# A change to a kernel

A Trainium2 kernel in raw Bass. Each change is traced through the code before it is run; then its result is given, and at the end why.

## The inputs

From the reference program:

~~~python
kernel_name = 'mk_decoder_postln_d1_seqx_r8_4365b9'
~~~

The reference program's inputs, by name, type and shape:

~~~text
x: float32 [8, 128, 128]
ctx_1024: float32 [8, 77, 128]
L0_attn_w_qkv: float32 [128, 3072]
L0_attn_w_conv: float32 [16, 1, 13, 1]
L0_attn_w_fc: float32 [1024, 128]
L0_attn_b_fc: float32 [128]
L0_ffn_gate_w: float32 [128, 8]
L0_ffn_w1: float32 [8, 128, 512]
L0_ffn_b1: float32 [8, 512]
L0_ffn_w2: float32 [8, 512, 128]
L0_ffn_b2: float32 [8, 128]
~~~

## The kernel

This version passes the check below. Parts that the changes do not touch are left out, as marked.

~~~python
from contextlib import ExitStack
import concourse.bass as bass
from concourse import mybir
F32 = mybir.dt.float32
U32 = mybir.dt.uint32
ALU = mybir.AluOpType
ACT = mybir.ActivationFunctionType
AX_X = mybir.AxisListType.X
P = 128
B, N, D = 8, 128, 128
H, DH = 16, 64
M = 32
L = N // M
ITERS = 6
K = 13
S = 77
E, F = 8, 512
FK = F // P
PAIRS = H // 2
HG = H // 4
GROUPS = B * HG
CH = 4
GC = GROUPS // CH
NB = B * N // P + E - 1
EPS = 1e-5
BANK = 512
def cubic_factors():
    r = 4.0
    for _ in range(60):
        r -= (((r - 7) * r + 15) * r - 13) / ((3 * r - 14) * r + 15)
    return r, r - 7, 13 / r
ROOT, QB, QA = cubic_factors()
def program(nc, x, ctx_in, w_qkv, w_conv, w_fc, b_fc, gate_w, w1, b1, w2, b2, out):
    ctx = ExitStack()
    with ctx:
        def sb(name, shape, dtype=F32):
            return ctx.enter_context(nc.sbuf_tensor(name, shape, dtype))
        def sem(name):
            return ctx.enter_context(nc.semaphore(name))
        bank = [ctx.enter_context(nc.psum_tensor(f"bank{i}", [P, BANK], F32)) for i in range(8)]
        ident = sb("ident", [P, P])
        eye_a = sb("eye_a", [P, M])
        ones = sb("ones", [1, P])
# ... lines 44 to 47 left out
        WT = sb("WT", [P, 3, PAIRS, D])
        wfc = sb("wfc", [P, PAIRS, D])
        NV = sb("NV", [P, H, D])
        qkl = sb("qkl", [P, PAIRS, 2, B * M])
        GG = sb("GG", [P, B, 2, H, M])
        A1 = sb("A1", [P, B, H, M])
        E3 = sb("E3", [P, B, HG, N])
        E3T = sb("E3T", [P, 2, BANK])
        YT = sb("YT", [P, 2, BANK])
        A2 = sb("A2", [P, GROUPS, M])
        A2T = sb("A2T", [P, GROUPS, M])
        V = sb("V", [P, GROUPS, 2, M])
        MM = sb("MM", [P, GROUPS, 2, M])
        GB = sb("GB", [P, GROUPS, M])
        Tt = sb("Tt", [P, H, N])
        taps = sb("taps", [H, K])
        tapr = sb("tapr", [H, 2 * P - 1])
        ctxn = sb("ctxn", [S, B, D])
        ctxT = sb("ctxT", [P, B, S])
# ... lines 67 to 70 left out
        b1n = sb("b1n", [E * FK, P])
        b1T = sb("b1T", [P, E * FK])
# ... lines 73 to 75 left out
        before = sb("before", [P, P])
# ... lines 77 to 84 left out
        CC = gg_flat[:, 0:4096].rearrange("p (b h m) -> p b h m", b=B, h=H)
        U = gg_flat[:, 4096:8192].rearrange("p (b g d) -> p b g d", b=B, g=HG)
        CT = A1[:].rearrange("p b h m -> p (b h m)").rearrange("p (b g n) -> p b g n", b=B, g=HG)
        xTr = GB[:].rearrange("p g m -> p (g m)").rearrange("p (b n) -> p b n", b=B)
        R = E3
# ... lines 90 to 106 left out
        Pd = qkl[:].rearrange("p a w c -> p (a w c)").rearrange("p (g c) -> p g c", g=GROUPS)
        Qd = WT[:].rearrange("p w a d -> p (w a d)").rearrange("p (s g c) -> p s g c", s=3, g=GC)
        in_x, in_wq, in_wk, in_wv = sem("in_x"), sem("in_wq"), sem("in_wk"), sem("in_wv")
        in_wfc, in_ctx, in_taps, in_bfc = sem("in_wfc"), sem("in_ctx"), sem("in_taps"), sem("in_bfc")
        in_ffn, in_b1, taps_out, in_T = sem("in_ffn"), sem("in_b1"), sem("taps_out"), sem("in_T")
        out_done = sem("out_done")
        zero_done, ident_ready, const_ready = sem("zero_done"), sem("ident_ready"), sem("const_ready")
        taps_zero, taps_rev, taps_ready, xb_ready = (sem("taps_zero"), sem("taps_rev"), sem("taps_ready"),
                                                     sem("xb_ready"))
        ve, ac = sem("vector_step"), sem("scalar_step")
# ... lines 117 to 122 left out
        GG_mm, GG_even, GG_odd = sem("GG_mm"), sem("GG_even"), sem("GG_odd")
        peak_ready, peak_mm, cinv_ready, c_mm, c_ready = (sem("peak_ready"), sem("peak_mm"), sem("cinv_ready"),
                                                          sem("c_mm"), sem("c_ready"))
        P0_mm, P0_ready = sem("P0_mm"), sem("P0_ready")
        ctxT_mm, ctxT_ready, b1T_mm, b1T_ready = sem("ctxT_mm"), sem("ctxT_ready"), sem("b1T_mm"), sem("b1T_ready")
        NV_mm, NV_ready = sem("NV_mm"), sem("NV_ready")
        sim1_mm, sim1_shift, exp1_done, rsum1, A1_ready = (sem("sim1_mm"), sem("sim1_shift"), sem("exp1_done"),
                                                           sem("rsum1"), sem("A1_ready"))
        sim3_mm, max3_ready, exp3_done, rsum3, attn3_ready = (sem("sim3_mm"), sem("max3_ready"), sem("exp3_done"),
                                                              sem("rsum3"), sem("attn3_ready"))
        E3T_mm, E3T_ready, YT_mm, YT_ready = sem("E3T_mm"), sem("E3T_ready"), sem("YT_mm"), sem("YT_ready")
        R_mm, R_ready = sem("R_mm"), sem("R_ready")
        C_mm, C_even, C_odd = sem("C_mm"), sem("C_even"), sem("C_odd")
        CT_mm, CT_even, CT_odd = sem("CT_mm"), sem("CT_even"), sem("CT_odd")
        PV_mm, MQ_ready, QM_mm, V_ready = sem("PV_mm"), sem("MQ_ready"), sem("QM_mm"), sem("V_ready")
        U_mm, U_even, U_odd = sem("U_mm"), sem("U_even"), sem("U_odd")
        Pd_zero, Qd_zero = sem("Pd_zero"), sem("Qd_zero")
# ... lines 140 to 156 left out
        padded = nc.dram_tensor("padded_taps", (H, 2 * P - 1), F32)
        xs_dram = nc.dram_tensor("sorted_tokens", (NB * P, D), F32)
        ys_dram = nc.dram_tensor("sorted_outputs", (NB * P, D), F32)
# ... lines 160 to 170 left out
        def stat(name, lo=0, n=None):
            a, k = cols[name]
            return st[:, a + lo:a + lo + (k if n is None else n)]
        steps = ITERS * CH
        def v_count(k):
            return 5 * (k + 1) if k < steps - CH else 5 * (steps - CH) + 4 * (k + 1 - (steps - CH))
        def slot_rows(t):
            return t.ap().rearrange("(j p) d -> p j d", p=P)
        def quad(q):
            return slice(M * q, M * (q + 1))
# ... lines 181 to 214 left out
        def _(pool):
# ... lines 216 to 240 left out
            nc.gpsimd.tensor_scalar(tapr[:, P - 1:P], tapr[:, P - 1:P], 1.0, None, ALU.add).then_inc(taps_ready, 1)
            pool.wait_ge(ident_ready, 1)
            for q in range(4):
                eye = ident[quad(q), quad(q)]
                nc.gpsimd.tensor_scalar(eye_a[quad(q), :], eye, QA, None, ALU.mult).then_inc(const_ready, 1)
            pool.wait_ge(const_ready, 1 + E + 4)
            pool.wait_ge(xT_ready, 2)
            nc.gpsimd.tensor_copy(xTr, xT[:].rearrange("p (b n) -> p b n", b=B)[:, :, ::-1]).then_inc(xTr_ready, 1)
            pool.wait_ge(in_bfc, 16)
            nc.gpsimd.tensor_tensor(xb[:], x_sb[:], bfc[:].unsqueeze(1).broadcast_to([P, B, D]), ALU.add
                                    ).then_inc(xb_ready, 1)
            pool.wait_ge(GG_mm, H)
            nc.gpsimd.memset(Pd, 0.0).then_inc(Pd_zero, 1)
            pool.wait_ge(NV_mm, 2)
            nc.gpsimd.memset(Qd, 0.0).then_inc(Qd_zero, 1)
            for b in range(B):
                pool.wait_ge(rsum3, b + 1)
                nc.gpsimd.tensor_tensor(E3[:, b], E3[:, b], stat("r3", HG * b, HG).unsqueeze(2)
                                        .broadcast_to([P, HG, N]), ALU.mult).then_inc(attn3_ready, 1)
                pool.wait_ge(rsum1, b + 1)
                nc.gpsimd.tensor_tensor(A1[:, b], A1[:, b], stat("rs1", H * b, H).unsqueeze(2)
                                        .broadcast_to([P, H, M]), ALU.mult).then_inc(A1_ready, 1)
            pool.wait_ge(QM_mm, steps)
            nc.gpsimd.memset(xs, 0.0).then_inc(xs_zero, 1)
            pool.wait_ge(x2_ready, B)
            pool.wait_ge(xs_cleared, 16)
            pool.wait_ge(slot_ready, 1)
            for b in range(B):
                nc.gpsimd.indirect_dma_start(out=xs_dram.ap(), out_offset=bass.IndirectOffsetOnAxis(slot_u[:, b:b + 1], 0),
                                             in_=x2[:, b, :], in_offset=None).then_inc(xs_sent, 16)
            pool.wait_ge(ys_sent, 16 * NB)
            for b in range(B):
                nc.gpsimd.indirect_dma_start(out=yg[:, b, :], out_offset=None, in_=ys_dram.ap(),
# ... lines 274 to 276 left out
        def _(pe):
# ... lines 278 to 309 left out
            for h in range(H):
                if h < 2:
                    pe.wait_ge(sim2_shift, h + 1)
                if h >= 8:
                    pe.wait_ge(GG_even if h % 2 == 0 else GG_odd, (h - 8) // 2 + 1)
                k = slice(DH * (h % 2), DH * (h % 2) + DH)
                mm(bank[(2 + h) % 8][:, 0:256], WT[k, 0, h // 2, :], qkl[k, h // 2, 1, :], start=True, stop=True)
                mm(bank[(2 + h) % 8][:, 256:512], WT[k, 1, h // 2, :], qkl[k, h // 2, 0, :],
                   start=True, stop=True).then_inc(GG_mm, 1)
            pe.wait_ge(in_wfc, 16)
            pe.wait_ge(GG_odd, 7)
            pe.wait_ge(GG_even, 8)
            for p in range(PAIRS):
                for w in range(2):
                    k = slice(DH * w, DH * w + DH)
                    c = P * (p % 4)
                    i = mm(bank[(5 + p // 4 + 2 * w) % 8][:, c:c + P], WT[k, 2, p, :], wfc[k, p, :],
                           start=True, stop=True)
                if p % 4 == 3:
                    i.then_inc(NV_mm, 1)
            pe.wait_ge(in_ctx, 16)
            pe.wait_ge(GG_odd, 8)
            pe.wait_ge(in_b1, 16)
            for b in range(B):
                i = tr(bank[1][:, S * (b % 4):S * (b % 4) + S], ctxn[:, b, :], ident[0:S, 0:S])
                if b == 3:
                    i.then_inc(ctxT_mm, 1)
                    pe.wait_ge(ctxT_ready, 1)
            i.then_inc(ctxT_mm, 1)
            pe.wait_ge(ctxT_ready, 2)
            tr(bank[1][:, 0:E * FK], b1n[:], ident[0:E * FK, 0:E * FK]).then_inc(b1T_mm, 1)
            pe.wait_ge(peak_ready, 1)
            for w in range(2):
                i = tr(bank[2][0:1, P * w:P * w + P], stat("peak", w, 1), ident[:])
            i.then_inc(peak_mm, 1)
            pe.wait_ge(const_ready, 1)
            pe.wait_ge(cinv_ready, 1)
            mm(bank[2][:, 256:257], ones[:], stat("cinv")[0:1, :], start=True, stop=True).then_inc(c_mm, 1)
            pe.wait_ge(A2T_ready, 1)
            for g in range(GROUPS):
                for q in range(4):
                    t = A2T[quad(q), g, :]
                    i = mm(bank[3 + g // 16][quad(q), M * (g % 16):M * (g % 16) + M], t, t, start=True, stop=True)
                if g % 16 == 15:
                    i.then_inc(P0_mm, 1)
            pe.wait_ge(b1T_ready, 1)
            pe.wait_ge(c_ready, 1)
            pe.wait_ge(NV_ready, 2)
            pe.wait_ge(P0_ready, 12)
            pe.wait_ge(xTr_ready, 1)
            for s in range(B + 5):
                if s < B:
                    if s >= 2:
                        pe.wait_ge(sim1_shift, s - 1)
                    mm(bank[1 + s % 2][:], xTr[:, s, :], GG[:, s, 0].rearrange("p h m -> p (h m)"),
                       start=True, stop=True).then_inc(sim1_mm, 1)
                    if s >= 2:
                        pe.wait_ge(exp3_done, HG * (s - 1))
                    for g in range(HG):
                        i = mm(bank[5 + s % 2][:, N * g:N * g + N], GG[:, s, 1, 4 * g:4 * g + 4].rearrange("p h m -> p (h m)"),
                               xT[:, N * s:N * s + N], start=True, stop=True)
                    i.then_inc(sim3_mm, 1)
                if 3 <= s < B + 3:
                    b = s - 3
                    pe.wait_ge(attn3_ready, b + 1)
                    if b >= 1:
# ... lines 376 to 379 left out
                if 4 <= s < B + 4:
                    b = s - 4
                    pe.wait_ge(E3T_ready, b + 1)
                    if b >= 1:
                        pe.wait_ge(YT_ready, b)
                    mm(bank[0][:], x_sb[:, b, :], E3T[:, b % 2, :], start=True, stop=True).then_inc(YT_mm, 1)
                if s >= 5:
                    b = s - 5
                    pe.wait_ge(YT_ready, b + 1)
                    if b >= 2:
                        pe.wait_ge(R_ready, b - 1)
                    for h in range(H):
                        i = mm(bank[3 + b % 2][quad(h % 4), P * (h // 4):P * (h // 4) + P],
                               YT[:, b % 2, M * h:M * h + M], NV[:, h, :], start=True, stop=True)
                    i.then_inc(R_mm, 1)
            pe.wait_ge(A1_ready, B)
            pe.wait_ge(in_T, 16)
            pe.wait_ge(R_ready, B)
            for p in range(PAIRS):
                for w in range(2):
                    i = mm(bank[p][:, 256 * w:256 * w + 256], Tt[:, 2 * p + w, :], A1[:, :, 2 * p + w, :],
                           start=True, stop=True)
                i.then_inc(C_mm, 1)
            pe.wait_ge(C_even, 4)
            pe.wait_ge(C_odd, 4)
            for b in range(B):
                for g in range(HG):
                    i = tr(bank[b][:, N * g:N * g + N], CC[:, b, 4 * g:4 * g + 4].rearrange("p h m -> p (h m)"), ident[:])
                i.then_inc(CT_mm, 1)
            pe.wait_ge(CT_even, 4)
            pe.wait_ge(CT_odd, 4)
            pe.wait_ge(const_ready, 1 + E + 4)
            for k in range(steps + 2):
                if k < steps:
                    c = k % CH
                    if k >= CH:
                        pe.wait_ge(V_ready, 5 * (k - CH + 1))
                    if k >= 2:
                        pe.wait_ge(MQ_ready, 5 * (k - 1))
# ... lines 419 to 422 left out
                if k >= 2:
# ... lines 424 to 426 left out
                    if j >= 2:
                        pe.wait_ge(V_ready, v_count(j - 2))
                    for g in range(GC):
                        i = mm(bank[2 + c % 2][:, 64 * g + M * last:64 * g + 64], Qd[:, j % 3, g, :],
                               MM[:, GC * c + g, 1 if last else 0:2, :], start=True, stop=True)
                    i.then_inc(QM_mm, 1)
            for b in range(B):
                if b % 2 == 0:
                    pe.wait_ge(V_ready, v_count(steps - CH + b // 2))
                if b >= 4:
                    pe.wait_ge(U_even if b % 2 == 0 else U_odd, (b - 4) // 2 + 1)
                for g in range(HG):
                    i = mm(bank[4 + b % 4][:, D * g:D * g + D], Pd[:, HG * b + g, :], R[:, b, g, :],
                           start=True, stop=True)
                i.then_inc(U_mm, 1)
            for b in range(B):
                pe.wait_ge(U_even if b % 2 == 0 else U_odd, b // 2 + 1)
                for g in range(HG):
                    i = mm(bank[b // 4][:, D * (b % 4):D * (b % 4) + D], CT[:, b, g, :], U[:, b, g, :],
                           start=(g == 0), stop=(g == HG - 1))
                if b % 4 == 3:
                    i.then_inc(attn_mm, 1)
# ... lines 449 to 529 left out
        def _(act):
# ... lines 531 to 534 left out
            for n in range(6):
                act.wait_ge(WT_mm, n + 1)
                nc.scalar.copy(WT[:, n // 2, 4 * (n % 2):4 * (n % 2) + 4, :],
                               bank[(4 + n) % 8][:].rearrange("p (a d) -> p a d", a=4)).then_inc(WT_ready, 1)
                if n in (1, 3):
                    i = n // 2
                    act.wait_ge(sim2_shift, i + 1)
                    nc.scalar.activation(A2[:, 16 * i:16 * i + 16], A2[:, 16 * i:16 * i + 16], ACT.Exp,
                                         scale=DH ** -0.5 / L / L).then_inc(sim2_exp, 1)
            for h in range(0, H, 2):
                act.wait_ge(GG_mm, h + 1)
                nc.scalar.copy(GG[:, :, :, h, :].rearrange("p b w m -> p w b m"),
                bank[(2 + h) % 8][:].rearrange("p (w b m) -> p w b m", w=2, b=B)).then_inc(GG_even, 1)
            for n in range(2):
                act.wait_ge(NV_mm, n + 1)
                for w in range(2):
                    i = nc.scalar.copy(NV[:, 8 * n + w:8 * n + 8:2, :],
                                       bank[(5 + n + 2 * w) % 8][:].rearrange("p (a d) -> p a d", a=4))
                    i.then_inc(NV_ready if w else ac, 1)
            for n in range(2):
                act.wait_ge(ctxT_mm, n + 1)
                nc.scalar.copy(ctxT[:, 4 * n:4 * n + 4, :], bank[1][:, 0:4 * S].rearrange("p (a s) -> p a s", a=4)
                               ).then_inc(ctxT_ready, 1)
            act.wait_ge(b1T_mm, 1)
            nc.scalar.copy(b1T[:], bank[1][:, 0:E * FK]).then_inc(b1T_ready, 1)
            act.wait_ge(c_ready, 1)
            for n in range(2):
                act.wait_ge(P0_mm, n + 1)
                nc.scalar.activation(V[:, 16 * n:16 * n + 16, 0, :], bank[3 + n][:].rearrange("p (g m) -> p g m", g=16),
                                     ACT.Copy, scale=stat("c")).then_inc(P0_ready, 1)
                for q in range(4):
                    if n == 0 and q == 0:
                        act.wait_ge(Pd_zero, 1)
                    nc.scalar.activation(Pd[quad(q), 16 * n:16 * n + 16, quad(q)],
                                         bank[3 + n][quad(q), :].rearrange("p (g m) -> p g m", g=16),
                                         ACT.Copy, scale=stat("c")[quad(q), :]).then_inc(P0_ready, 1)
                nc.scalar.activation(V[:, 16 * n:16 * n + 16, 1, :], A2[:, 16 * n:16 * n + 16], ACT.Copy,
                                     scale=stat("c")).then_inc(P0_ready, 1)
            for s in range(B + 5):
                if s < B:
                    act.wait_ge(sim1_shift, s + 1)
                    nc.scalar.activation(A1[:, s], A1[:, s], ACT.Exp, scale=DH ** -0.5 / L).then_inc(exp1_done, 1)
                    act.wait_ge(max3_ready, s + 1)
                    for g in range(HG):
                        nc.scalar.activation(E3[:, s, g, :], bank[5 + s % 2][:, N * g:N * g + N], ACT.Exp,
                                             bias=stat("nm3", HG * s + g, 1), scale=DH ** -0.5 / L,
                                             accum_out=stat("s3", HG * s + g, 1)).then_inc(exp3_done, 1)
                if 4 <= s < B + 4:
                    act.wait_ge(YT_mm, s - 3)
                    nc.scalar.copy(YT[:, (s - 4) % 2, :], bank[0][:]).then_inc(YT_ready, 1)
                if s >= 5:
                    b = s - 5
                    act.wait_ge(R_mm, b + 1)
                    nc.scalar.copy(R[:, b], bank[3 + b % 2][:].rearrange("p (g d) -> p g d", g=HG)).then_inc(R_ready, 1)
            for p in range(1, PAIRS, 2):
                act.wait_ge(C_mm, p + 1)
                nc.scalar.copy(CC[:, :, 2 * p:2 * p + 2].rearrange("p b h m -> p h b m"), bank[p][:].rearrange("p (h b m) -> p h b m", h=2, b=B)
                               ).then_inc(C_odd, 1)
            for b in range(1, B, 2):
                act.wait_ge(CT_mm, b + 1)
                nc.scalar.copy(CT[:, b], bank[b][:].rearrange("p (g n) -> p g n", g=HG)).then_inc(CT_odd, 1)
            for k in range(steps):
                c, last = k % CH, k >= steps - CH
                act.wait_ge(QM_mm, k + 1)
                if not last:
                    nc.scalar.mul(V[:, GC * c:GC * c + GC],
                                  bank[2 + c % 2][:].rearrange("p (g w m) -> p g w m", g=GC, w=2),
                                  0.25).then_inc(V_ready, 1)
                for q in range(4):
                    ps = bank[2 + c % 2][quad(q), :].rearrange("p (g w m) -> p g w m", g=GC, w=2)
                    nc.scalar.mul(Pd[quad(q), GC * c:GC * c + GC, quad(q)], ps[:, :, 1 if last else 0, :],
                                  0.25).then_inc(V_ready, 1)
            for b in range(1, B, 2):
                act.wait_ge(U_mm, b + 1)
                nc.scalar.copy(U[:, b], bank[4 + b % 4][:].rearrange("p (g d) -> p g d", g=HG)).then_inc(U_odd, 1)
            act.wait_ge(var_ready, 1)
            nc.scalar.activation(stat("sd"), stat("sd"), ACT.Sqrt).then_inc(std_ready, 1)
            for n in range(2):
                act.wait_ge(cs_mm, n + 1)
                nc.scalar.activation(gx[:, 4 * n:4 * n + 4, :], bank[2 + n][0:S, :].rearrange("p (b n) -> p b n", b=4),
                                     ACT.Gelu_apprx_tanh).then_inc(gx_ready, 1)
            act.wait_ge(var_ready, 2)
            nc.scalar.activation(stat("sd"), stat("sd"), ACT.Sqrt).then_inc(std_ready, 1)
            act.wait_ge(gate_shift, 1)
            nc.scalar.activation(stat("gp"), stat("gp"), ACT.Exp).then_inc(gate_exp, 1)
            act.wait_ge(expert_ready, 1)
            experts = [act.value_load(expert_u[0:1, j:j + 1], min_val=0, max_val=E - 1) for j in range(NB)]
            for j in range(NB):
# ... lines 623 to 631 left out
        def _(dve):
            v = nc.vector
            count = [0]
            def step(ins):
                ins.then_inc(ve, 1)
                count[0] += 1
            def settle():
                dve.wait_ge(ve, count[0])
# ... lines 640 to 670 left out
            step(v.tensor_reduce(stat("peak", 0, 1), stat("cs"), AX_X, ALU.max))
            v.tensor_reduce(stat("peak", 1, 1), stat("rows"), AX_X, ALU.max).then_inc(peak_ready, 1)
            for h in range(1, H, 2):
                dve.wait_ge(GG_mm, h + 1)
                v.tensor_copy(GG[:, :, :, h, :].rearrange("p b w m -> p w b m"),
                bank[(2 + h) % 8][:].rearrange("p (w b m) -> p w b m", w=2, b=B)).then_inc(GG_odd, 1)
            dve.wait_ge(peak_mm, 1)
            step(v.tensor_reduce(stat("pk")[0:1, :], bank[2][0:1, 0:256].rearrange("p (w n) -> p w n", w=2),
                                 AX_X, ALU.max))
            settle()
            step(v.tensor_tensor(stat("prod")[0:1, :], stat("pk", 0, 1)[0:1, :], stat("pk", 1, 1)[0:1, :], ALU.mult))
            settle()
            v.reciprocal(stat("cinv")[0:1, :], stat("prod")[0:1, :]).then_inc(cinv_ready, 1)
            dve.wait_ge(c_mm, 1)
            v.tensor_copy(stat("c"), bank[2][:, 256:257]).then_inc(c_ready, 1)
            for s in range(B + 3):
                if s < B:
                    ps = bank[1 + s % 2][:].rearrange("p (h m) -> p h m", h=H)
# ... lines 689 to 694 left out
                    v.tensor_tensor(A1[:, s], ps, stat("mx1", H * s, H).unsqueeze(2).broadcast_to([P, H, M]),
                                    ALU.subtract).then_inc(sim1_shift, 1)
                    v.tensor_scalar(stat("nm3", HG * s, HG), stat("nm3", HG * s, HG), -DH ** -0.5 / L, None,
                                    ALU.mult).then_inc(max3_ready, 1)
# ... lines 699 to 704 left out
                if 1 <= s < B + 1:
                    b = s - 1
                    dve.wait_ge(exp3_done, HG * (b + 1))
                    v.reciprocal(stat("r3", HG * b, HG), stat("s3", HG * b, HG)).then_inc(rsum3, 1)
                    dve.wait_ge(exp1_done, b + 1)
                    step(v.tensor_reduce(stat("rs1", H * b, H), A1[:, b], AX_X, ALU.add))
                    settle()
                    v.reciprocal(stat("rs1", H * b, H), stat("rs1", H * b, H)).then_inc(rsum1, 1)
            for p in range(0, PAIRS, 2):
                dve.wait_ge(C_mm, p + 1)
                v.tensor_copy(CC[:, :, 2 * p:2 * p + 2].rearrange("p b h m -> p h b m"), bank[p][:].rearrange("p (h b m) -> p h b m", h=2, b=B)
                              ).then_inc(C_even, 1)
            for b in range(0, B, 2):
                dve.wait_ge(CT_mm, b + 1)
                v.tensor_copy(CT[:, b], bank[b][:].rearrange("p (g n) -> p g n", g=HG)).then_inc(CT_even, 1)
            dve.wait_ge(Qd_zero, 1)
            dve.wait_ge(const_ready, 1 + E + 4)
            for k in range(steps):
                c = k % CH
                g = slice(GC * c, GC * c + GC)
                if k >= CH:
                    dve.wait_ge(V_ready, 5 * (k - CH) + 1)
                else:
                    dve.wait_ge(P0_ready, 6 * (c // 2 + 1))
                step(v.scalar_tensor_tensor(out=GB[:, g], in0=V[:, g, 0, :], scalar=QB,
                                            in1=eye_a[:].unsqueeze(1).broadcast_to([P, GC, M]),
                                            op0=ALU.mult, op1=ALU.add))
                dve.wait_ge(PV_mm, k + 1)
                ps = bank[c % 2][:].rearrange("p (g w m) -> p g w m", g=GC, w=2)
                v.scalar_tensor_tensor(out=MM[:, g].rearrange("p g w m -> p (g w m)"),
                                       in0=V[:, g].rearrange("p g w m -> p (g w m)"), scalar=ROOT,
                                       in1=bank[c % 2][:], op0=ALU.mult, op1=ALU.subtract).then_inc(MQ_ready, 1)
                settle()
                if k >= 3:
                    dve.wait_ge(QM_mm, k - 2)
                for q in range(4):
                    v.tensor_tensor(Qd[quad(q), k % 3, :, quad(q)], GB[quad(q), g], ps[quad(q), :, 0, :], ALU.add
                                    ).then_inc(MQ_ready, 1)
            for b in range(0, B, 2):
                dve.wait_ge(U_mm, b + 1)
                v.tensor_copy(U[:, b], bank[4 + b % 4][:].rearrange("p (g d) -> p g d", g=HG)).then_inc(U_even, 1)
            def layer_norm(n, src, dst, ready):
                settle()
                for b in range(B):
                    step(v.bn_stats(stat("bn", 6 * b, 6), src[:, b, :]))
                settle()
                for b in range(B):
                    step(v.bn_aggr(stat("mv", 2 * b, 2), stat("bn", 6 * b, 6)))
                settle()
                v.tensor_scalar(stat("sd"), stat("mv").rearrange("p (b w) -> p b w", w=2)[:, :, 1], EPS, None,
                                ALU.add).then_inc(var_ready, 1)
                dve.wait_ge(std_ready, n + 1)
                step(v.reciprocal(stat("rstd"), stat("sd")))
                settle()
                for b in range(B):
                    v.tensor_scalar(dst[:, b, :], src[:, b, :], stat("mv", 2 * b, 1), stat("rstd", b, 1),
                                    ALU.subtract, ALU.mult).then_inc(ready, 1)
            dve.wait_ge(xb_ready, 1)
            for n in range(2):
                dve.wait_ge(attn_mm, n + 1)
                step(v.tensor_tensor(y[:, 4 * n:4 * n + 4, :], xb[:, 4 * n:4 * n + 4, :],
                                     bank[n][:].rearrange("p (b d) -> p b d", b=4), ALU.add))
            layer_norm(0, y, x1, x1_ready)
            for n in range(2):
                dve.wait_ge(x1T_mm, n + 1)
# ... lines 770 to 868 left out
INS = ["x", "ctx_1024", "L0_attn_w_qkv", "L0_attn_w_conv", "L0_attn_w_fc", "L0_attn_b_fc", "L0_ffn_gate_w",
       "L0_ffn_w1", "L0_ffn_b1", "L0_ffn_w2", "L0_ffn_b2"]
def kernel(**inputs):
# ... lines 872 to 876 left out
    for name in INS:
        a = np.ascontiguousarray(inputs[name])
        arrays["in_" + name] = a
        args.append(nc.dram_tensor("in_" + name, a.shape, mybir.dt.from_np(a.dtype), kind="ExternalInput").ap())
    args.append(nc.dram_tensor("out_x", (B, N, D), F32, kind="ExternalOutput").ap())
# ... lines 882 to 885 left out
~~~

## The check

Each version is built for the chip and then run in the instruction-level simulator with its race detector on. The run must end, and the outputs must be finite and agree with the reference within bounds. A version can fail by a data race, a semaphore race, a deadlock, NaN or inf, wrong values, a read of memory that it has not written, or a refusal by the build. The simulator fills memory that was never written with NaN and refuses most reads of bytes that still belong to an earlier tile.

## Change 1, to the kernel above

~~~diff
--- before.py
+++ after.py
@@ -123,7 +123,7 @@
         GG_mm, GG_even, GG_odd = sem("GG_mm"), sem("GG_even"), sem("GG_odd")
         peak_ready, peak_mm, cinv_ready, c_mm, c_ready = (sem("peak_ready"), sem("peak_mm"), sem("cinv_ready"),
                                                           sem("c_mm"), sem("c_ready"))
-        P0_mm, P0_ready = sem("P0_mm"), sem("P0_ready")
+        P0_mm, P0_ready, W0_ready = sem("P0_mm"), sem("P0_ready"), sem("W0_ready")
         ctxT_mm, ctxT_ready, b1T_mm, b1T_ready = sem("ctxT_mm"), sem("ctxT_ready"), sem("b1T_mm"), sem("b1T_ready")
         NV_mm, NV_ready = sem("NV_mm"), sem("NV_ready")
         sim1_mm, sim1_shift, exp1_done, rsum1, A1_ready = (sem("sim1_mm"), sem("sim1_shift"), sem("exp1_done"),
@@ -251,8 +251,10 @@
                                     ).then_inc(xb_ready, 1)
             pool.wait_ge(GG_mm, H)
             nc.gpsimd.memset(Pd, 0.0).then_inc(Pd_zero, 1)
-            pool.wait_ge(NV_mm, 2)
-            nc.gpsimd.memset(Qd, 0.0).then_inc(Qd_zero, 1)
+            pool.wait_ge(c_ready, 1)
+            for n in range(2):
+                nc.gpsimd.tensor_scalar(V[:, 16 * n:16 * n + 16, 1, :], A2[:, 16 * n:16 * n + 16], stat("c"), None,
+                                        ALU.mult).then_inc(W0_ready, 1)
             for b in range(B):
                 pool.wait_ge(rsum3, b + 1)
                 nc.gpsimd.tensor_tensor(E3[:, b], E3[:, b], stat("r3", HG * b, HG).unsqueeze(2)
@@ -260,6 +262,8 @@
                 pool.wait_ge(rsum1, b + 1)
                 nc.gpsimd.tensor_tensor(A1[:, b], A1[:, b], stat("rs1", H * b, H).unsqueeze(2)
                                         .broadcast_to([P, H, M]), ALU.mult).then_inc(A1_ready, 1)
+            pool.wait_ge(NV_mm, 2)
+            nc.gpsimd.memset(Qd, 0.0).then_inc(Qd_zero, 1)
             pool.wait_ge(QM_mm, steps)
             nc.gpsimd.memset(xs, 0.0).then_inc(xs_zero, 1)
             pool.wait_ge(x2_ready, B)
@@ -316,46 +320,38 @@
                 mm(bank[(2 + h) % 8][:, 0:256], WT[k, 0, h // 2, :], qkl[k, h // 2, 1, :], start=True, stop=True)
                 mm(bank[(2 + h) % 8][:, 256:512], WT[k, 1, h // 2, :], qkl[k, h // 2, 0, :],
                    start=True, stop=True).then_inc(GG_mm, 1)
+            pe.wait_ge(peak_ready, 1)
+            pe.wait_ge(GG_even, 7)
+            for w in range(2):
+                i = tr(bank[0][0:1, P * w:P * w + P], stat("peak", w, 1), ident[:])
+            i.then_inc(peak_mm, 1)
+            def head_values(n, first, second):
+                for p in range(4 * n, 4 * n + 4):
+                    for w in range(2):
+                        k = slice(DH * w, DH * w + DH)
+                        c = P * (p % 4)
+                        i = mm(bank[second if w else first][:, c:c + P], WT[k, 2, p, :], wfc[k, p, :],
+                               start=True, stop=True)
+                i.then_inc(NV_mm, 1)
+            def context_transposed(n):
+                for b in range(4 * n, 4 * n + 4):
+                    i = tr(bank[7][:, S * (b % 4):S * (b % 4) + S], ctxn[:, b, :], ident[0:S, 0:S])
+                i.then_inc(ctxT_mm, 1)
+            def squares(n):
+                for g in range(16 * n, 16 * n + 16):
+                    for q in range(4):
+                        t = A2T[quad(q), g, :]
+                        i = mm(bank[3 + n][quad(q), M * (g % 16):M * (g % 16) + M], t, t, start=True, stop=True)
+                i.then_inc(P0_mm, 1)
             pe.wait_ge(in_wfc, 16)
             pe.wait_ge(GG_odd, 7)
-            pe.wait_ge(GG_even, 8)
-            for p in range(PAIRS):
-                for w in range(2):
-                    k = slice(DH * w, DH * w + DH)
-                    c = P * (p % 4)
-                    i = mm(bank[(5 + p // 4 + 2 * w) % 8][:, c:c + P], WT[k, 2, p, :], wfc[k, p, :],
-                           start=True, stop=True)
-                if p % 4 == 3:
-                    i.then_inc(NV_mm, 1)
-            pe.wait_ge(in_ctx, 16)
-            pe.wait_ge(GG_odd, 8)
-            pe.wait_ge(in_b1, 16)
-            for b in range(B):
-                i = tr(bank[1][:, S * (b % 4):S * (b % 4) + S], ctxn[:, b, :], ident[0:S, 0:S])
-                if b == 3:
-                    i.then_inc(ctxT_mm, 1)
-                    pe.wait_ge(ctxT_ready, 1)
-            i.then_inc(ctxT_mm, 1)
-            pe.wait_ge(ctxT_ready, 2)
-            tr(bank[1][:, 0:E * FK], b1n[:], ident[0:E * FK, 0:E * FK]).then_inc(b1T_mm, 1)
-            pe.wait_ge(peak_ready, 1)
-            for w in range(2):
-                i = tr(bank[2][0:1, P * w:P * w + P], stat("peak", w, 1), ident[:])
-            i.then_inc(peak_mm, 1)
+            head_values(0, 4, 7)
             pe.wait_ge(const_ready, 1)
             pe.wait_ge(cinv_ready, 1)
-            mm(bank[2][:, 256:257], ones[:], stat("cinv")[0:1, :], start=True, stop=True).then_inc(c_mm, 1)
+            mm(bank[0][:, 256:257], ones[:], stat("cinv")[0:1, :], start=True, stop=True).then_inc(c_mm, 1)
             pe.wait_ge(A2T_ready, 1)
-            for g in range(GROUPS):
-                for q in range(4):
-                    t = A2T[quad(q), g, :]
-                    i = mm(bank[3 + g // 16][quad(q), M * (g % 16):M * (g % 16) + M], t, t, start=True, stop=True)
-                if g % 16 == 15:
-                    i.then_inc(P0_mm, 1)
-            pe.wait_ge(b1T_ready, 1)
-            pe.wait_ge(c_ready, 1)
-            pe.wait_ge(NV_ready, 2)
-            pe.wait_ge(P0_ready, 12)
+            pe.wait_ge(GG_even, 8)
+            pe.wait_ge(GG_odd, 8)
             pe.wait_ge(xTr_ready, 1)
             for s in range(B + 5):
                 if s < B:
@@ -369,6 +365,24 @@
                         i = mm(bank[5 + s % 2][:, N * g:N * g + N], GG[:, s, 1, 4 * g:4 * g + 4].rearrange("p h m -> p (h m)"),
                                xT[:, N * s:N * s + N], start=True, stop=True)
                     i.then_inc(sim3_mm, 1)
+                if s == 0:
+                    pe.wait_ge(NV_ready, 1)
+                    pe.wait_ge(in_ctx, 16)
+                    context_transposed(0)
+                    squares(0)
+                if s == 1:
+                    pe.wait_ge(ctxT_ready, 1)
+                    context_transposed(1)
+                    pe.wait_ge(c_ready, 1)
+                    pe.wait_ge(in_b1, 16)
+                    tr(bank[0][:, 0:E * FK], b1n[:], ident[0:E * FK, 0:E * FK]).then_inc(b1T_mm, 1)
+                    squares(1)
+                if s == 2:
+                    pe.wait_ge(b1T_ready, 1)
+                    pe.wait_ge(ctxT_ready, 2)
+                    head_values(1, 0, 7)
+                if s == 3:
+                    pe.wait_ge(NV_ready, 2)
                 if 3 <= s < B + 3:
                     b = s - 3
                     pe.wait_ge(attn3_ready, b + 1)
@@ -386,30 +400,35 @@
                 if s >= 5:
                     b = s - 5
                     pe.wait_ge(YT_ready, b + 1)
+                    if b < 2:
+                        pe.wait_ge(P0_ready, 5 * (b + 1))
                     if b >= 2:
                         pe.wait_ge(R_ready, b - 1)
                     for h in range(H):
                         i = mm(bank[3 + b % 2][quad(h % 4), P * (h // 4):P * (h // 4) + P],
                                YT[:, b % 2, M * h:M * h + M], NV[:, h, :], start=True, stop=True)
                     i.then_inc(R_mm, 1)
+            def convolution(first):
+                for p in range(first, first + 4):
+                    if p >= 4:
+                        pe.wait_ge(C_even if p % 2 == 0 else C_odd, (p - 4) // 2 + 1)
+                    for w in range(2):
+                        i = mm(bank[4 + p % 4][:, 256 * w:256 * w + 256], Tt[:, 2 * p + w, :], A1[:, :, 2 * p + w, :],
+                               start=True, stop=True)
+                    i.then_inc(C_mm, 1)
+            pe.wait_ge(W0_ready, 2)
+            pe.wait_ge(YT_ready, B)
+            pe.wait_ge(sim1_shift, B)
+            pe.wait_ge(exp3_done, HG * B)
+            pe.wait_ge(R_ready, B - 1)
+            pe.wait_ge(in_T, 16)
             pe.wait_ge(A1_ready, B)
-            pe.wait_ge(in_T, 16)
-            pe.wait_ge(R_ready, B)
-            for p in range(PAIRS):
-                for w in range(2):
-                    i = mm(bank[p][:, 256 * w:256 * w + 256], Tt[:, 2 * p + w, :], A1[:, :, 2 * p + w, :],
-                           start=True, stop=True)
-                i.then_inc(C_mm, 1)
-            pe.wait_ge(C_even, 4)
-            pe.wait_ge(C_odd, 4)
-            for b in range(B):
-                for g in range(HG):
-                    i = tr(bank[b][:, N * g:N * g + N], CC[:, b, 4 * g:4 * g + 4].rearrange("p h m -> p (h m)"), ident[:])
-                i.then_inc(CT_mm, 1)
-            pe.wait_ge(CT_even, 4)
-            pe.wait_ge(CT_odd, 4)
-            pe.wait_ge(const_ready, 1 + E + 4)
             for k in range(steps + 2):
+                if k == steps:
+                    pe.wait_ge(R_ready, B)
+                    convolution(0)
+                if k == steps + 1:
+                    convolution(4)
                 if k < steps:
                     c = k % CH
                     if k >= CH:
@@ -430,19 +449,29 @@
                         i = mm(bank[2 + c % 2][:, 64 * g + M * last:64 * g + 64], Qd[:, j % 3, g, :],
                                MM[:, GC * c + g, 1 if last else 0:2, :], start=True, stop=True)
                     i.then_inc(QM_mm, 1)
-            for b in range(B):
-                if b % 2 == 0:
-                    pe.wait_ge(V_ready, v_count(steps - CH + b // 2))
+            pe.wait_ge(C_even, 4)
+            pe.wait_ge(C_odd, 4)
+            for b in range(B):
+                if b >= 4:
+                    pe.wait_ge(CT_even if b % 2 == 0 else CT_odd, (b - 4) // 2 + 1)
+                for g in range(HG):
+                    i = tr(bank[4 + b % 4][:, N * g:N * g + N], CC[:, b, 4 * g:4 * g + 4].rearrange("p h m -> p (h m)"),
+                           ident[:])
+                i.then_inc(CT_mm, 1)
+            pe.wait_ge(V_ready, v_count(steps - 1))
+            for b in range(B):
                 if b >= 4:
                     pe.wait_ge(U_even if b % 2 == 0 else U_odd, (b - 4) // 2 + 1)
                 for g in range(HG):
-                    i = mm(bank[4 + b % 4][:, D * g:D * g + D], Pd[:, HG * b + g, :], R[:, b, g, :],
+                    i = mm(bank[b % 4][:, D * g:D * g + D], Pd[:, HG * b + g, :], R[:, b, g, :],
                            start=True, stop=True)
                 i.then_inc(U_mm, 1)
+            pe.wait_ge(CT_even, 4)
+            pe.wait_ge(CT_odd, 4)
             for b in range(B):
                 pe.wait_ge(U_even if b % 2 == 0 else U_odd, b // 2 + 1)
                 for g in range(HG):
-                    i = mm(bank[b // 4][:, D * (b % 4):D * (b % 4) + D], CT[:, b, g, :], U[:, b, g, :],
+                    i = mm(bank[4 + b // 4][:, D * (b % 4):D * (b % 4) + D], CT[:, b, g, :], U[:, b, g, :],
                            start=(g == 0), stop=(g == HG - 1))
                 if b % 4 == 3:
                     i.then_inc(attn_mm, 1)
@@ -545,31 +574,29 @@
                 act.wait_ge(GG_mm, h + 1)
                 nc.scalar.copy(GG[:, :, :, h, :].rearrange("p b w m -> p w b m"),
                 bank[(2 + h) % 8][:].rearrange("p (w b m) -> p w b m", w=2, b=B)).then_inc(GG_even, 1)
-            for n in range(2):
+            def head_values(n, first, second):
                 act.wait_ge(NV_mm, n + 1)
-                for w in range(2):
-                    i = nc.scalar.copy(NV[:, 8 * n + w:8 * n + 8:2, :],
-                                       bank[(5 + n + 2 * w) % 8][:].rearrange("p (a d) -> p a d", a=4))
-                    i.then_inc(NV_ready if w else ac, 1)
-            for n in range(2):
+                nc.scalar.copy(NV[:, 8 * n:8 * n + 8:2, :], bank[first][:].rearrange("p (a d) -> p a d", a=4)
+                               ).then_inc(ac, 1)
+                nc.scalar.copy(NV[:, 8 * n + 1:8 * n + 8:2, :], bank[second][:].rearrange("p (a d) -> p a d", a=4)
+                               ).then_inc(NV_ready, 1)
+            def context_transposed(n):
                 act.wait_ge(ctxT_mm, n + 1)
-                nc.scalar.copy(ctxT[:, 4 * n:4 * n + 4, :], bank[1][:, 0:4 * S].rearrange("p (a s) -> p a s", a=4)
+                nc.scalar.copy(ctxT[:, 4 * n:4 * n + 4, :], bank[7][:, 0:4 * S].rearrange("p (a s) -> p a s", a=4)
                                ).then_inc(ctxT_ready, 1)
-            act.wait_ge(b1T_mm, 1)
-            nc.scalar.copy(b1T[:], bank[1][:, 0:E * FK]).then_inc(b1T_ready, 1)
-            act.wait_ge(c_ready, 1)
-            for n in range(2):
+            def first_P(n, quads):
                 act.wait_ge(P0_mm, n + 1)
-                nc.scalar.activation(V[:, 16 * n:16 * n + 16, 0, :], bank[3 + n][:].rearrange("p (g m) -> p g m", g=16),
-                                     ACT.Copy, scale=stat("c")).then_inc(P0_ready, 1)
-                for q in range(4):
-                    if n == 0 and q == 0:
-                        act.wait_ge(Pd_zero, 1)
+                if 0 in quads:
+                    act.wait_ge(c_ready, 1)
+                    act.wait_ge(Pd_zero, 1)
+                    nc.scalar.activation(V[:, 16 * n:16 * n + 16, 0, :],
+                                         bank[3 + n][:].rearrange("p (g m) -> p g m", g=16),
+                                         ACT.Copy, scale=stat("c")).then_inc(P0_ready, 1)
+                for q in quads:
                     nc.scalar.activation(Pd[quad(q), 16 * n:16 * n + 16, quad(q)],
                                          bank[3 + n][quad(q), :].rearrange("p (g m) -> p g m", g=16),
                                          ACT.Copy, scale=stat("c")[quad(q), :]).then_inc(P0_ready, 1)
-                nc.scalar.activation(V[:, 16 * n:16 * n + 16, 1, :], A2[:, 16 * n:16 * n + 16], ACT.Copy,
-                                     scale=stat("c")).then_inc(P0_ready, 1)
+            head_values(0, 4, 7)
             for s in range(B + 5):
                 if s < B:
                     act.wait_ge(sim1_shift, s + 1)
@@ -579,6 +606,20 @@
                         nc.scalar.activation(E3[:, s, g, :], bank[5 + s % 2][:, N * g:N * g + N], ACT.Exp,
                                              bias=stat("nm3", HG * s + g, 1), scale=DH ** -0.5 / L,
                                              accum_out=stat("s3", HG * s + g, 1)).then_inc(exp3_done, 1)
+                if s == 0:
+                    context_transposed(0)
+                if s == 1:
+                    first_P(0, (0, 1))
+                    context_transposed(1)
+                    act.wait_ge(b1T_mm, 1)
+                    nc.scalar.copy(b1T[:], bank[0][:, 0:E * FK]).then_inc(b1T_ready, 1)
+                if s == 2:
+                    head_values(1, 0, 7)
+                    first_P(0, (2, 3))
+                if s == 3:
+                    first_P(1, (0, 1))
+                if s == 4:
+                    first_P(1, (2, 3))
                 if 4 <= s < B + 4:
                     act.wait_ge(YT_mm, s - 3)
                     nc.scalar.copy(YT[:, (s - 4) % 2, :], bank[0][:]).then_inc(YT_ready, 1)
@@ -586,15 +627,14 @@
                     b = s - 5
                     act.wait_ge(R_mm, b + 1)
                     nc.scalar.copy(R[:, b], bank[3 + b % 2][:].rearrange("p (g d) -> p g d", g=HG)).then_inc(R_ready, 1)
-            for p in range(1, PAIRS, 2):
-                act.wait_ge(C_mm, p + 1)
-                nc.scalar.copy(CC[:, :, 2 * p:2 * p + 2].rearrange("p b h m -> p h b m"), bank[p][:].rearrange("p (h b m) -> p h b m", h=2, b=B)
-                               ).then_inc(C_odd, 1)
-            for b in range(1, B, 2):
-                act.wait_ge(CT_mm, b + 1)
-                nc.scalar.copy(CT[:, b], bank[b][:].rearrange("p (g n) -> p g n", g=HG)).then_inc(CT_odd, 1)
             for k in range(steps):
                 c, last = k % CH, k >= steps - CH
+                if k >= steps - 2:
+                    for p in (1, 3) if k == steps - 2 else (5, 7):
+                        act.wait_ge(C_mm, p + 1)
+                        nc.scalar.copy(CC[:, :, 2 * p:2 * p + 2].rearrange("p b h m -> p h b m"),
+                                       bank[4 + p % 4][:].rearrange("p (h b m) -> p h b m", h=2, b=B)
+                                       ).then_inc(C_odd, 1)
                 act.wait_ge(QM_mm, k + 1)
                 if not last:
                     nc.scalar.mul(V[:, GC * c:GC * c + GC],
@@ -605,8 +645,11 @@
                     nc.scalar.mul(Pd[quad(q), GC * c:GC * c + GC, quad(q)], ps[:, :, 1 if last else 0, :],
                                   0.25).then_inc(V_ready, 1)
             for b in range(1, B, 2):
+                act.wait_ge(CT_mm, b + 1)
+                nc.scalar.copy(CT[:, b], bank[4 + b % 4][:].rearrange("p (g n) -> p g n", g=HG)).then_inc(CT_odd, 1)
+            for b in range(1, B, 2):
                 act.wait_ge(U_mm, b + 1)
-                nc.scalar.copy(U[:, b], bank[4 + b % 4][:].rearrange("p (g d) -> p g d", g=HG)).then_inc(U_odd, 1)
+                nc.scalar.copy(U[:, b], bank[b % 4][:].rearrange("p (g d) -> p g d", g=HG)).then_inc(U_odd, 1)
             act.wait_ge(var_ready, 1)
             nc.scalar.activation(stat("sd"), stat("sd"), ACT.Sqrt).then_inc(std_ready, 1)
             for n in range(2):
@@ -675,14 +718,14 @@
                 v.tensor_copy(GG[:, :, :, h, :].rearrange("p b w m -> p w b m"),
                 bank[(2 + h) % 8][:].rearrange("p (w b m) -> p w b m", w=2, b=B)).then_inc(GG_odd, 1)
             dve.wait_ge(peak_mm, 1)
-            step(v.tensor_reduce(stat("pk")[0:1, :], bank[2][0:1, 0:256].rearrange("p (w n) -> p w n", w=2),
+            step(v.tensor_reduce(stat("pk")[0:1, :], bank[0][0:1, 0:256].rearrange("p (w n) -> p w n", w=2),
                                  AX_X, ALU.max))
             settle()
             step(v.tensor_tensor(stat("prod")[0:1, :], stat("pk", 0, 1)[0:1, :], stat("pk", 1, 1)[0:1, :], ALU.mult))
             settle()
             v.reciprocal(stat("cinv")[0:1, :], stat("prod")[0:1, :]).then_inc(cinv_ready, 1)
             dve.wait_ge(c_mm, 1)
-            v.tensor_copy(stat("c"), bank[2][:, 256:257]).then_inc(c_ready, 1)
+            v.tensor_copy(stat("c"), bank[0][:, 256:257]).then_inc(c_ready, 1)
             for s in range(B + 3):
                 if s < B:
                     ps = bank[1 + s % 2][:].rearrange("p (h m) -> p h m", h=H)
@@ -710,13 +753,6 @@
                     step(v.tensor_reduce(stat("rs1", H * b, H), A1[:, b], AX_X, ALU.add))
                     settle()
                     v.reciprocal(stat("rs1", H * b, H), stat("rs1", H * b, H)).then_inc(rsum1, 1)
-            for p in range(0, PAIRS, 2):
-                dve.wait_ge(C_mm, p + 1)
-                v.tensor_copy(CC[:, :, 2 * p:2 * p + 2].rearrange("p b h m -> p h b m"), bank[p][:].rearrange("p (h b m) -> p h b m", h=2, b=B)
-                              ).then_inc(C_even, 1)
-            for b in range(0, B, 2):
-                dve.wait_ge(CT_mm, b + 1)
-                v.tensor_copy(CT[:, b], bank[b][:].rearrange("p (g n) -> p g n", g=HG)).then_inc(CT_even, 1)
             dve.wait_ge(Qd_zero, 1)
             dve.wait_ge(const_ready, 1 + E + 4)
             for k in range(steps):
@@ -725,7 +761,8 @@
                 if k >= CH:
                     dve.wait_ge(V_ready, 5 * (k - CH) + 1)
                 else:
-                    dve.wait_ge(P0_ready, 6 * (c // 2 + 1))
+                    dve.wait_ge(P0_ready, 5 * (c // 2 + 1))
+                    dve.wait_ge(W0_ready, c // 2 + 1)
                 step(v.scalar_tensor_tensor(out=GB[:, g], in0=V[:, g, 0, :], scalar=QB,
                                             in1=eye_a[:].unsqueeze(1).broadcast_to([P, GC, M]),
                                             op0=ALU.mult, op1=ALU.add))
@@ -740,9 +777,16 @@
                 for q in range(4):
                     v.tensor_tensor(Qd[quad(q), k % 3, :, quad(q)], GB[quad(q), g], ps[quad(q), :, 0, :], ALU.add
                                     ).then_inc(MQ_ready, 1)
+            for p in range(0, PAIRS, 2):
+                dve.wait_ge(C_mm, p + 1)
+                v.tensor_copy(CC[:, :, 2 * p:2 * p + 2].rearrange("p b h m -> p h b m"),
+                              bank[4 + p % 4][:].rearrange("p (h b m) -> p h b m", h=2, b=B)).then_inc(C_even, 1)
+            for b in range(0, B, 2):
+                dve.wait_ge(CT_mm, b + 1)
+                v.tensor_copy(CT[:, b], bank[4 + b % 4][:].rearrange("p (g n) -> p g n", g=HG)).then_inc(CT_even, 1)
             for b in range(0, B, 2):
                 dve.wait_ge(U_mm, b + 1)
-                v.tensor_copy(U[:, b], bank[4 + b % 4][:].rearrange("p (g d) -> p g d", g=HG)).then_inc(U_even, 1)
+                v.tensor_copy(U[:, b], bank[b % 4][:].rearrange("p (g d) -> p g d", g=HG)).then_inc(U_even, 1)
             def layer_norm(n, src, dst, ready):
                 settle()
                 for b in range(B):
@@ -763,7 +807,7 @@
             for n in range(2):
                 dve.wait_ge(attn_mm, n + 1)
                 step(v.tensor_tensor(y[:, 4 * n:4 * n + 4, :], xb[:, 4 * n:4 * n + 4, :],
-                                     bank[n][:].rearrange("p (b d) -> p b d", b=4), ALU.add))
+                                     bank[4 + n][:].rearrange("p (b d) -> p b d", b=4), ALU.add))
             layer_norm(0, y, x1, x1_ready)
             for n in range(2):
                 dve.wait_ge(x1T_mm, n + 1)
~~~

### Trace

1. Hunks in order.
- New semaphore W0_ready.
- Pool: the Qd memset moves below the attention loop; two `tensor_scalar` write V[..., 1, :] from A2 and stat("c").
- PE: peak transposes move up, to bank 0; the NV matmuls split over banks 4/7, then 0/7; ctx transposes go to bank 7, b1 to bank 0, cinv to bank 0; squares stay in banks 3/4, and all three groups go inside the `s` loop.
- PE loop end: R waits on P0_ready; the convolution moves into the `k` loop at banks 4-7; the const_ready wait goes.
- PE tail: CT on banks 4-7, U on banks 0-3, attention on banks 4/5.
- ACT: matching helpers, C_odd copies inside the `k` loop, CT_odd after it, U from `bank[b % 4]`.
- DVE: pk and c read bank 0; C_even/CT_even copies move behind the `k` loop; the P0_ready threshold is 5 per half plus W0_ready; `y` reads `bank[4 + n]`.

2. Pool V write. V[..., 1, :] now comes from Pool, [P,16,M] in SBUF, with a [P,1] scalar in SBUF, so no PSUM operand. It waits `c_ready`, which DVE raises after the `stat("c")` copy. Readers: PE waits `W0_ready, 2` before the `k` loop and DVE waits `W0_ready, c // 2 + 1`. Both V halves have a writer before use.

3. P0_ready count. `first_P(0, (0, 1))` gives 1 + 2 = 3, `(2, 3)` gives 2, total 5; n=1 reaches 10. DVE asks 5 for c=0,1 and 10 for c=2,3. PE asks 5 at s=5 and 10 at s=6, before R overwrites banks 3 and 4. The counts match; all increments come from ACT, a strict FIFO.

4. Qd memset. Qd overlays WT; the last WT readers are the second head_values matmuls, raising NV_mm to 2, and Pool waits for that. DVE still waits Qd_zero before its first Qd write. Pool reaches the memset once rsum3 and rsum1 hit 8, both raised in DVE's earlier `s` loop, so no cycle appears.

5. PE peak transposes. The GG loop uses `bank[(2 + h) % 8]`:
- h=0 bank 2, h=6 bank 0, h=7 bank 1
- h=12 bank 6, h=13 bank 7
- h=14: 16 % 8 = bank 0; h=15 bank 1
ACT copies even h in order: h=0 gives GG_even 1, h=12 gives 7, h=14 gives 8. The new code is `pe.wait_ge(peak_ready, 1)`, `pe.wait_ge(GG_even, 7)`, then `tr(bank[0][0:1, P * w:P * w + P], ...)`. Question: has ACT finished reading bank 0 for h=14?

6. GG_even = 7 proves only that h=12 was copied out of bank 6. The h=14 copy waits `GG_mm, 15`, reads all 512 columns of bank 0 and only then gives GG_even 8. Could peak_ready supply the order? DVE raises it before its odd GG copies, independent of ACT's h=14 copy. PE's own waits inside the loop reach `GG_even, 4` at h=14, covering h=6. `pe.wait_ge(GG_even, 8)` now stands after head_values(0), the cinv matmul and the A2T wait, below the transposes.

7. Thus the write of partition 0, columns 0-255 of bank 0 and ACT's `nc.scalar.copy(GG[:, :, :, h, :] ...)` for h=14 touch the same bytes with no wait between them. PE program order puts the transposes right behind the h=15 matmuls, which is exactly when ACT may be reading. The Trainium skill's "PSUM — Partial Sum Buffer" also says engines must be kept apart per bank × quadrant, so the bank use itself collides. The missing order is independent of schedule. In the old code these transposes used bank 2, whose last GG tenant was h=8, well covered.

8. Other early banks. head_values(0, 4, 7): bank 4's last tenant is h=10, GG_even 6, covered by 7; bank 7 is h=13, GG_odd 7, waited. The cinv matmul into bank 0 column 256 follows cinv_ready, which is after DVE's odd copies but again not after GG_even 8: `pe.wait_ge(GG_even, 8)` comes later. It is a second instance of the same gap.

9. The `s` loop. sim1 at s=0 takes bank 1 (h=15, GG_odd 8 waited). ctx in bank 7 follows NV_ready 1. squares(1) in bank 4 also follows NV_ready 1. b1 in bank 0 waits c_ready. head_values(1, 0, 7) waits b1T_ready and ctxT_ready 2. At s=1 ACT needs PE's s=1 work, issued after ctxT_ready 1, which ACT raises at s=0. At s=2 PE needs b1T_ready, from ACT's s=1. No circular wait. The E3T lines are partly left out, so their bank is not judged.

10. Convolution. PE at k=24 waits R_ready 8 and runs p=0..3 on banks 4-7, then QM for j=22. ACT at k=22 takes p=1,3 (C_mm 4) before QM_mm 23: available. PE at k=25 wants C_even 1, 2 and C_odd 1, 2; DVE leaves its loop needing only PV_mm 24 and QM_mm 21, so it can supply C_even. ACT at k=23 takes p=5,7 and then QM_mm 24. This order ends. Before the loop, R_ready 7 clears bank 3 and sim1_shift 8 clears banks 1 and 2; exp3_done 32 covers banks 5 and 6.

11. Tail. CC fills the first half of gg_flat after all GG reads. CT overlays A1, written only after all convolutions. U on banks 0-3 waits v_count(23), which covers ACT's QM reads; PV_mm/MQ order covers banks 0 and 1. attention on banks 4/5 waits CT_even/CT_odd 4. Later PE writers of those banks are left out and are not judged.

12. Weighing: the counts, overlays and waits for the moved blocks hold, with one gap in the printed code. Bank 0 is rewritten by the peak transposes under GG_even 7 while the h=14 copy needs 8. It arises early in the kernel and no path orders it, so an unordered PSUM access should be reported ahead of any value comparison. Altered GG values would be a consequence.

Verdict before the run: it fails with a data race (chance of passing: 4 in 100).

### Result

The version failed with a data race.

~~~text
PsumBankConflict: PSUM bank conflict (core 0): Activation READ(bank0) and the earlier PE WRITE(bank0) both use PSUM bank 0, partitions 0-31, and nothing orders them: the earlier instruction is PE instruction #210 and engine Activation is only synchronized with PE instructions through #206.
Prior Instruction I-502 :  PE Matmult out=[dt.float32@bank0_set+128:[[512, 1], [1, 128]]] in=[dt.float32@ident_set:[[128, 128], [1, 128]], dt.float32@st_set+129:[[1152, 128], [1, 1]]] start_tensor_calc=True stop_tensor_calc=True is_transpose=True tile_size=(128, 32) tile_position=(0, 0)  update:S[peak_mm]++1
Current Instruction I-2478 : ACT TensorCopy wait:S[GG_mm]>=15 out=[dt.float32@GG_set+448:[[8192, 128], [512, 2], [1024, 8], [1, 32]]] in=[dt.float32@bank0_set:[[512, 128], [1, 512]]]  update:S[GG_even]++1
~~~

## Trying a fix

Steps 5 to 7 found this fault. ACT I-2478, waiting GG_mm>=15, is the h=14 copy from bank 0 that gives GG_even 8; PE #210 is the w=1 peak transpose, admitted by GG_even 7. Raising that wait to 8 also covers the cinv matmul named in step 8.

~~~diff
--- before.py
+++ after.py
@@ -322,5 +322,5 @@
                    start=True, stop=True).then_inc(GG_mm, 1)
             pe.wait_ge(peak_ready, 1)
-            pe.wait_ge(GG_even, 7)
+            pe.wait_ge(GG_even, 8)
             for w in range(2):
                 i = tr(bank[0][0:1, P * w:P * w + P], stat("peak", w, 1), ident[:])
~~~

GG_even 8 is raised by the h=14 copy itself, so both transposes and the cinv matmul follow it. ACT needs only GG_mm 15, already issued by PE, so the wait adds no cycle. DVE reads the transposes' result in bank 0 only after peak_mm. The risk is a second fault in the moved banks, mainly where the E3T, PV or later routing lines are left out; the printed counts and waits elsewhere agree. Chance of passing: 86 in 100.

The patched version passed the check.

The run confirms that `pe.wait_ge(GG_even, 8)` orders the transposes behind the h=14 copy and that no deadlock follows; the patched version was not run on a chip. It cures the fault. The overlap of that copy with the transposes was the fault itself. The matmuls of `head_values(0, 4, 7)`, whose banks 4 and 7 need no GG_even 8, now wait for that copy as well. The later GG_even 8 wait becomes redundant. Moving the transposes below that later wait would not do: it stands after `pe.wait_ge(cinv_ready, 1)`, and DVE raises cinv_ready only after peak_mm, which the transposes raise, so PE would never get past it.

## Why change 1 failed

A write to a PSUM bank by one engine must be ordered after another engine's read of the same bank and quadrant. The rule comes from the message and from the Trainium skill's "PSUM — Partial Sum Buffer". By that page a chip would be harmed: overlap raises `PSUM_COLLISION` and mostly returns wrong data to the reader.

Before the change, `pe.wait_ge(GG_even, 8)` stood ahead of the transposes, and their bank 2 had its last GG tenant at h=8, the fifth even copy.

The trace in hindsight. The trace's verdict was right, and steps 5 to 7 decided it.

Step 1 says of the moved matmul groups that "all three groups go inside the `s` loop". That is false of the first half of the NV matmuls: `head_values(0, 4, 7)` stays before the loop, as step 8 reads it.

Step 10 has a false phrase, "needing only PV_mm 24 and QM_mm 21". At k=23 DVE also waits `V_ready, 5 * (k - CH) + 1`, which is 96. ACT raises that at its k=19, before any convolution wait, so the conclusion of no cycle stands.

The second instance in step 8, the cinv matmul in bank 0, is real by the code but not named by the message; in the patched version the earlier wait for 8 covers it. Step 10's QM for j=22 and step 9's bank use lean on partly left-out lines. The passing run supports the remaining order in the simulator only.

To carry over. When a matmul or transpose moves earlier into a PSUM bank of a rotating set, compute which iteration last held that bank and check that the wait reaches its copy's count, on the engine that makes that copy. If the repair picks another bank, check that bank's next writer too.
